# A change to a kernel

A Trainium2 kernel in raw Bass. Each change is traced through the code before it is run; then its result is given, and at the end why.

## The inputs

From the reference program:

~~~python
kernel_name = 'mk_recurrent_d1_jaxref_r4_aa4fe6'
_drawn_inputs = setup_inputs
def setup_inputs(seed: int=0):
    np.random.seed(seed)
    _w = jnp.asarray
    def _L0_attn_setup():
        import jax, jax.numpy as jnp
        import numpy as np
        D_MODEL = 512
        N_HEADS = 16
        SEQ_LEN = 512
        BATCH = 2
        BIAS_MAX = 8.0
        def alibi_bias(n_heads, seq_len, dtype):
            pos = jnp.arange(1 - seq_len, 1, dtype=dtype)
            m = jnp.arange(1, n_heads + 1, dtype=dtype) * (BIAS_MAX / n_heads)
            slopes = 1.0 / 2.0 ** m
            return pos[None, :] * slopes[:, None]
        key = jax.random.key(seed)
        k1, k2, k3 = jax.random.split(key, 3)
        s = 1.0 / np.sqrt(D_MODEL)
        x = jax.random.normal(k1, (BATCH, SEQ_LEN, D_MODEL), dtype=jnp.float32)
        Wqkv = jax.random.normal(k2, (3 * D_MODEL, D_MODEL), dtype=jnp.float32) * s
        b_qkv = jnp.zeros((3 * D_MODEL,), dtype=jnp.float32)
        Wout = jax.random.normal(k3, (D_MODEL, D_MODEL), dtype=jnp.float32) * s
        b_out = jnp.zeros((D_MODEL,), dtype=jnp.float32)
        return {'x': x, 'Wqkv': Wqkv, 'b_qkv': b_qkv, 'Wout': Wout, 'b_out': b_out}
    _L0_attn_in = _L0_attn_setup()
    def _L0_ffn_setup():
        import jax, jax.numpy as jnp
        import numpy as np
        DIM = 512
        HIDDEN = 2048
        NUM_EXPERTS = 2
        BATCH, SEQ = (4, 256)
        key = jax.random.key(seed)
        k1, k2, k3, k4 = jax.random.split(key, 4)
        x = jax.random.normal(k1, (BATCH, SEQ, DIM), dtype=jnp.float32)
        w_router = jax.random.normal(k2, (NUM_EXPERTS, DIM), dtype=jnp.float32) * (1.0 / np.sqrt(DIM))
        w_fc = jax.random.normal(k3, (NUM_EXPERTS, HIDDEN, DIM), dtype=jnp.float32) * (1.0 / np.sqrt(DIM))
        w_proj = jax.random.normal(k4, (NUM_EXPERTS, DIM, HIDDEN), dtype=jnp.float32) * (1.0 / np.sqrt(HIDDEN))
        return {'x': x, 'w_router': w_router, 'w_fc': w_fc, 'w_proj': w_proj}
    _L0_ffn_in = _L0_ffn_setup()
    _d = {'L0_attn_x': _L0_attn_in['x'], 'L0_attn_Wqkv': _L0_attn_in['Wqkv'], 'L0_attn_b_qkv': _L0_attn_in['b_qkv'], 'L0_attn_Wout': _L0_attn_in['Wout'], 'L0_attn_b_out': _L0_attn_in['b_out'], 'L0_ffn_w_router': _L0_ffn_in['w_router'], 'L0_ffn_w_fc': _L0_ffn_in['w_fc'], 'L0_ffn_w_proj': _L0_ffn_in['w_proj']}
    _x0 = _d['L0_attn_x']
    _d['L0_attn_x'] = jax.random.normal(jax.random.fold_in(jax.random.key(seed), 1), (8, 512, 512), dtype=_x0.dtype)
    del _x0
    return _d
def setup_inputs(seed=0):
    import zlib
    import numpy as np
    out = dict(_drawn_inputs(seed))
    spreads = {'L0_attn_b_qkv': (0.0, 0.1), 'L0_attn_b_out': (0.0, 0.1)}
    factors = {}
    for name, (base, spread) in spreads.items():
        noise = np.random.default_rng([zlib.crc32(name.encode()), seed]).standard_normal(out[name].shape)
        drawn = base * np.exp(spread * noise) if base else spread * noise
        out[name] = jnp.asarray(drawn.astype(out[name].dtype))
    for name, factor in factors.items():
        out[name] = (out[name] * factor).astype(out[name].dtype)
    return out
~~~

## The kernel

This version passes the check below. Parts that the changes do not touch are left out, as marked.

~~~python
import concourse.bass as bass
from concourse import mybir
from concourse.alu_op_type import AluOpType as ALU
from contextlib import ExitStack
import numpy as np
P = 128
B, S, D = 8, 512, 512
H, HD = 16, 32
TOK = B * S
KC = D // P
QB = S // P
HG = P // HD
NG = H // HG
# ... lines 14 to 16 left out
TT = 256
SLOTS = TOK // TT + 1
MROW = 8
MASK = -float(2 ** 40)
# ... lines 21 to 27 left out
AX = mybir.AxisListType
RMAX = bass.bass_isa.ReduceOp.max
C_ID, C_LT, C_BASE, C_F, C_TOK, C_NSL, C_SLOT = 0, 128, 256, 768, 772, 776, 792
C_N = C_SLOT + SLOTS
(X_SWQ, X_RPM, X_SWO, X_SWR, X_PA, X_PM, X_PAO, X_PAR, X_CK, X_CC, X_CS, X_CR, X_T0, X_T1,
 X_S1, X_S2, X_CY, X_PA1, X_PA2, X_N) = range(20)
def constants():
    c = np.zeros((P, C_N), np.float32)
    p = np.arange(P)
    c[:, C_ID:C_ID + P] = np.eye(P)
# ... lines 38 to 49 left out
def wait(eng, sem, value, apart=None):
# ... lines 51 to 53 left out
    if apart is not None and not isinstance(value, int):
        eng.sem_inc(apart, 1)
def within(n, lo, hi):
    return not isinstance(n, int) or lo <= n < hi
# ... lines 58 to 63 left out
JOBS = [("q", 0, 2), ("ctx", -1, 3), ("k", 0, 2), ("q", 0, 3), ("k", 0, 3),
# ... lines 65 to 74 left out
NJOB = len(JOBS)
ABANKS = 2
S_LEAD, M_LEAD, E_LEAD, N_LEAD = 4, 3, 2, 1
def job_exists(b, pos):
    return not isinstance(b, int) or 0 <= b + JOBS[pos][1] < B
def head_at(b, n):
    return (b, n) if 0 <= n < H else ((b + 1, n - H) if n >= H else (b - 1, n + H))
def attention_block(nc, ctx, io, sc, conf, esum, mall, eslot, eint, tint, ebase):
    with ExitStack() as mem:
        sb = lambda n, s, d: mem.enter_context(nc.sbuf_tensor(n, s, d))
        wqkv = sb("wqkv", [P, KC, 2, 3 * D], F16)
        pt = sb("pt", [P, 2, HG, CAUSAL], F32)
        pr = sb("pr", [P, HG, CAUSAL], F32)
        v = sb("v", [P, 2, QB, D], F32)
# ... lines 89 to 91 left out
        bout = sb("bout", [P, D], F32)
        cf = sb("cf", [P, S], F32)
        xin = sb("xin", [P, QB, D], F32)
        xn = sb("xn", [P, QB, D], F32)
# ... lines 96 to 99 left out
        so = sb("so", [P, QB, D], F32)
        wst = sb("wst", [P, 2048], F32)
        wout = sb("wout", [P, NG, 2, D], F16)
# ... lines 103 to 111 left out
        am = sb("am", [P, 8], F32)
        n0 = sb("n0", [P, 4], F32)
        n0i = sb("n0i", [P, 2], I32)
        tf = sb("tf", [P, SLOTS], F32)
# ... lines 116 to 122 stand in the diff
        half = sb("half", [P, QB], F32)
        rstd = sb("rstd", [P, 2, QB], F32)
        mn = sb("mn", [P, HG * QB], F32)
# ... lines 126 to 138 left out
        meta = sb("meta", [P, QB, MROW], F32)
        psA = [mem.enter_context(nc.psum_tensor(f"psA{i}", [P, 512], F32)) for i in range(ABANKS)]
        psS = [mem.enter_context(nc.psum_tensor(f"psS{i}", [P, 512], F32)) for i in range(3)]
# ... lines 142 to 148 stand in the diff
             "R_done R_part R2_done logits_read rank_read e_ready nd_ready rexp_done meta_ready m_in wmax_in wmax_done "
             "apart_dve apart_sp apart_pool dve_link wm_link pool_link meta_out routed scaled "
             "fam_turned fam_row fam_spread").split()
# ... lines 152 to 158 left out
    wq_f = wflat[:, 0:KC * 3 * D]
    wo_f = so
    def weight_parts():
        src = wq_f.rearrange("p (k w n) -> p k w n", k=KC, w=3)
        dst = [wqkv[:, :, a, :].rearrange("p k (w n) -> p k w n", w=3) for a in range(2)]
        for w, c in ((0, slice(0, P)), (None, None), (1, slice(0, P)), (0, slice(P, 2 * P)), (1, slice(P, 2 * P)),
                     (2, slice(0, D)), (0, slice(2 * P, D)), (1, slice(2 * P, D))):
            if w is None:
                yield wr[:, :, 0, :], wr[:, :, 1, :], wr_f[:].rearrange("p (k n) -> p k n", n=E), X_SWR
            else:
                yield dst[0][:, :, w, c], dst[1][:, :, w, c], src[:, :, w, c], X_SWQ
        for g in range(NG):
            yield wout[:, g, 0, :], wout[:, g, 1, :], wo_f[:, g, :], X_SWO
    def job_count(b, p):
        kind, db, i = JOBS[p]
        if kind in ("logits", "rank"):
            return s[kind + "_read"], b + db + 1
        n = (b + db) * QB + i
        if kind == "ctx":
            return s["ctx_staged"], n + 1
# ... lines 179 to 189 stand in the diff
        for i in range(QB):
            sp.dma_start(xin[:, i, :], io["x"][i * P:(i + 1) * P, :]).then_inc(x_in[i], 16)
            if i == 1:
                sp.dma_start(conf[:], io["const"]).then_inc(s["const_in"], 16)
        sp.dma_start(wr_f[:], io["wr"]).then_inc(s["wr_in"], 16)
        sp.dma_start(bqk[:], io["bqkv"]).then_inc(s["wr_in"], 16)
        for kc in range(KC):
            c = kc * 3 * D
            sp.dma_start(wq_f[:, c:c + 3 * D], io["wqkv"][:, c:c + 3 * D]).then_inc(wq_in[kc], 16)
        sp.dma_start(wo_f[:].rearrange("p g n -> p (g n)"), io["wout"]).then_inc(s["w_in"], 16)
        sp.dma_start(bout[:], io["bout"]).then_inc(s["bout_in"], 16)
        def stack(b, g):
# ... lines 202 to 204 left out
            par = g % 2
            for w, dst, parts in ((0, qs, (0, 1, 0, 1)), (1, ks, (0, 0, 1, 1))):
                wait(sp, s["qk_hi"], u * 2 + 1 + w, s["apart_sp"])
                wait(sp, s["qk_lo"], u * 2 + 1 + w, s["apart_sp"])
                wait(sp, stacked[w][par], (b * 2 + g // 2) * 64, s["apart_sp"])
                sp.dma_start(io["qk"][w, par].rearrange("a p n -> p a n"),
# ... lines 211 to 213 left out
                for r in range(4):
                    sp.dma_start(dst[r * HD:(r + 1) * HD, par, :, :],
                                 io["qk"][w, par, parts[r]].rearrange("(j d) n -> d j n", j=HG)
                                 ).then_inc(stacked[w][par], 16)
        def iteration(b, odd):
            if within(b, 0, B - 1):
                for i in range(QB):
                    wait(sp, s["xn_ready"], b * QB + i + 1, s["apart_sp"])
                    sp.dma_start(xin[:, i, :], io["x"][bass.ds((b + 1) * S + i * P, P), :]
# ... lines 223 to 251 left out
        ffn["sync"](sp, range(6, ffn["pieces"]))
        for i in range(QB):
            sp.wait_ge(s_out[i], 16 * (B + 1))
# ... lines 255 to 260 stand in the diff
                    bb, q = bb - 1, q + NJOB
                if isinstance(bb, int) and bb < -1:
                    break
                if job_exists(bb, q):
                    if JOBS[p] != ("q", 1, 0) or JOBS[q][0] != "x":
                        wait(pe, *job_count(bb, q))
                    break
                q -= ABANKS
            return psA[p % ABANKS]
        def products(ps, pairs, mid, done):
            for n, (a, x) in enumerate(pairs):
                if n == len(pairs) // 2:
                    mid()
                last = nc.tensor.matmul(ps, a, x, start=(n == 0), stop=(n == len(pairs) - 1))
            last.then_inc(done, 1)
        PARTS = ((0, 0), (1, 0), (0, 1))
        def job(b, odd, p, mid):
            kind, db, i = JOBS[p]
            batch, par = b + db, (odd + db) % 2
            if b == -1 and JOBS[p] in SPLIT_FOR:
                pe.wait_ge(s["w_split_lo"], SPLIT_FOR[JOBS[p]])
            if b == 0 and JOBS[p] in (("q", 0, 2), ("k", 0, 2)):
                pe.wait_ge(s["w_split_lo"], 7 + (kind == "k"))
            if b == 1 and (kind, i) == ("o", 0):
                pe.wait_ge(s["w_split_lo"], NSPLIT)
            if kind in ("q", "k"):
                if (kind, db, i) == ("q", 1, 0):
                    wait(pe, s["xT_lo"], (batch + 1) * QB)
                ps = bank(b, p)
                col = (kind == "k") * D + i * P
                products(ps[:], [(wqkv[:, kc, a, col:col + P], xT[:, par, x, kc, :])
                                 for x, a in PARTS for kc in range(KC)], mid, s["qk_done"])
            elif kind == "v":
                ps = bank(b, p)
                products(ps[:], [(xT[:, par, x, kc, i * P:(i + 1) * P], wqkv[:, kc, a, 2 * D:3 * D])
                                 for x, a in PARTS for kc in range(KC)], mid, s["V_done"])
            elif kind == "o":
# ... lines 298 to 306 left out
            elif kind == "logits":
                ps = bank(b, p)
                for t in range(QB):
                    products(ps[:, t * E:(t + 1) * E],
                             [(xT[:, par, x, kc, t * P:(t + 1) * P], wr[:, kc, a, :])
                              for x, a in PARTS for kc in range(KC)],
                             mid if t == QB - 1 else lambda: None,
                             s["R_done"] if t == QB - 1 else s["R_part"])
            elif kind == "rank":
# ... lines 316 to 320 left out
            else:
                ps = bank(b, p)
                mid()
                wait(pe, s["xn_ready"], batch * QB + i + 1)
                for kc in range(KC):
                    last = nc.tensor.transpose(ps[:, kc * P:(kc + 1) * P], xn[:, i, kc * P:(kc + 1) * P],
                                               conf[:, C_ID:C_ID + P])
                last.then_inc(s["xT_done"], 1)
        def scores(b, h):
            g, j = h // HG, h % HG
            par = g % 2
            n = (b * H + h) * QB
            if j == 0:
                for w in range(2):
                    wait(pe, stacked[w][par], (b * 2 + g // 2 + 1) * 64)
            for i in range(QB):
                if i != 1:
                    wait(pe, s["ttr_done"], n - QB + max(i, 1) + 1)
                nc.tensor.matmul(rows[i], qs[:, par, j, i * P:(i + 1) * P],
                                 ks[:, par, j, 0:(i + 1) * P], start=True, stop=True
                                 ).then_inc(s["S_done"], 1)
        def ptrans(b, g, j, r):
# ... lines 343 to 347 left out
            ps = psT[r]
# ... lines 349 to 353 left out
            for kb in kbs:
                for i in range(kb, QB):
                    o = SEG[kb] - SEG[kbs[0]] + (i - kb) * P
                    c = ROWOFF[i] + kb * P
                    last = nc.tensor.transpose(ps[:, o:o + P], pr[:, j, c:c + P],
                                               conf[:, C_ID:C_ID + P])
            last.then_inc(s["T_done"], 1)
        def pv(b, g, par, psC):
# ... lines 362 to 366 left out
            for kb in range(QB):
                w = S - kb * P
                for j in range(HG):
                    c = (g * HG + j) * HD
                    last = nc.tensor.matmul(
                        psC[j * HD:(j + 1) * HD, kb * P:S], v[:, par, kb, c:c + HD],
                        pt[:, g % 2, j, SEG[kb]:SEG[kb] + w], start=(kb == 0), stop=(kb == QB - 1))
            last.then_inc(s["PV_done"], 1)
        def iteration(b, odd):
            for step in range(H):
                g, j = step // HG, step % HG
                ptrans(b, g, j, 0)
                todo = [p for p in STEP[step] if job_exists(b, p) and JOBS[p][0] != "ctx"]
                def between():
                    ptrans(b, g, j, 1)
                if not todo:
                    between()
# ... lines 384 to 389 stand in the diff
                for p in STEP[step]:
                    if JOBS[p][0] == "ctx" and job_exists(b, p):
                        db = JOBS[p][1]
                        pv(b + db, JOBS[p][2], (odd + db) % 2, bank(b, p))
                if b == B - 1 and step == 12:
                    pe.wait_ge(s["wm_link"], 4 * B)
                    pe.wait_ge(s["O_evac"], (B - 1) * QB)
# ... lines 397 to 414 stand in the diff
        def read_out(kind, b, i, par, ps):
            if kind in ("q", "k"):
                w, n = int(kind == "k"), (b * NG + i) * 2
                wait(act, s["qk_done"], n + 1 + w)
                wait(act, s["qk_lo"], n - 1 + w)
                nc.scalar.activation(stage[:, w, :], ps[:], ACT.Identity,
                                     bias=bqs[:, w * NG + i:w * NG + i + 1],
                                     scale=cq[:, i:i + 1] if w == 0 else sc[:, X_CK:X_CK + 1]
                                     ).then_inc(s["qk_staged"], 1)
            elif kind == "ctx":
# ... lines 425 to 427 left out
                nc.scalar.activation(cf[:], ps[:], ACT.Identity, bias=bqs[:, 2 * NG + i:2 * NG + i + 1],
                                     scale=sc[:, X_CC:X_CC + 1]).then_inc(s["ctx_staged"], 1)
            elif kind == "x":
# ... lines 431 to 435 left out
                nc.scalar.activation(xT[:, par, 0, :, i * P:(i + 1) * P],
                                     ps[:].rearrange("p (k n) -> p k n", k=KC),
                                     ACT.Copy, scale=1024.0).then_inc(s["xT_hi"], 1)
            elif kind == "v":
# ... lines 440 to 442 left out
                nc.scalar.activation(v[:, par, i, :], ps[:], ACT.Copy,
                                     scale=2.0 ** -19).then_inc(s["V_out"], 1)
        def iteration(b, odd):
            more = within(b, -1, B - 1)
            for step in range(H):
# ... lines 448 to 455 stand in the diff
                    if not within(b, 0, B):
                        return
                    kbs = TJOBS[r]
# ... lines 459 to 463 left out
                    nc.scalar.activation(pt[:, g % 2, j, o:o + w], psT[r][:, 0:w], ACT.Copy
                                         ).then_inc(s["T_act"], 1)
                def exps(i):
# ... lines 467 to 473 left out
                    nc.scalar.activation(p_, p_, ACT.Exp, bias=mn[:, c:c + 1], scale=-1.0,
                                         accum_out=den[:, c:c + 1]).then_inc(s["exp_done"], 1)
                if j == (1 if b < B else 0):
                    for args in jobs(b, odd, step // HG * HG, ("ctx",)):
# ... lines 478 to 483 left out
                for args in jobs(b, odd, step):
# ... lines 485 to 487 left out
                    ffn["turn_hi"](act, 0, 0, 0)
                    ffn["split_hi"](act, range(0, 1))
                if (b, step) == (B, 0):
# ... lines 491 to 496 stand in the diff
        batches(act, iteration)
        ffn["scalar"](act)
    def att_vector(dve, ffn):
        n_setup = [0]
        def setup(ins):
            n_setup[0] += 1
            ins.then_inc(s["setup"], 1)
            dve.wait_ge(s["setup"], n_setup[0])
# ... lines 505 to 511 stand in the diff
        nc.vector.memset(am[:], 0.0)
        nc.vector.memset(meta[:], 0.0)
        setup(nc.vector.memset(t0[:], 0.0))
        x = lambda c, n=1: sc[:, c:c + n]
        ts = nc.vector.tensor_scalar
        def pow2(dst, src):
            setup(ts(dst.bitcast(I32), src.bitcast(I32), 0x7F800000, None, ALU.bitwise_and))
        def magnitudes(step):
            def largest(c, src, *arrived):
# ... lines 521 to 530 stand in the diff
                dve.wait_ge(s["largest"], 1)
                nc.vector.tensor_reduce(am[:, 0:1], am[:, 4:4 + KC], AX.X, ALU.max).then_inc(s["absmax"], 1)
        def low_parts(first, last):
            for n in range(first, last):
                hi, lo, src, c = list(weight_parts())[n]
                dve.wait_ge(s["w_split_hi"], n + 1)
# ... lines 537 to 553 stand in the diff
                ts(x(X_CR), x(X_PAR), 2.0 ** -24, None, ALU.mult)
                ts(bqs[:], bqk[:], x(X_RPM), None, ALU.mult)
                setup(ts(cq[:], conf[:, C_F:C_F + NG], x(X_T1), None, ALU.mult))
                ts(cq[:], cq[:], 2.0 ** -30, None, ALU.mult)
                setup(nc.vector.tensor_tensor(bqs[:, 0:NG], bqs[:, 0:NG], conf[:, C_F:C_F + NG], ALU.mult))
                ts(bqs[:, 0:NG], bqs[:, 0:NG], 2.0 ** -6, None, ALU.mult).then_inc(s["biases"], 1)
                low_parts(1, 5)
                nc.vector.tensor_copy(lt16[:], conf[:, C_LT:C_LT + P])
                setup(nc.vector.tensor_copy(tid[:], conf[:, C_TOK:C_TOK + QB]))
        def prepare_late(step):
            if step == 8:
                low_parts(5, 6)
            if step == 9:
                setup(ts(x(X_T0), x(X_PM), x(X_PM), 2.0 ** -22, ALU.mult, ALU.mult))
# ... lines 568 to 593 stand in the diff
                setup(ts(n0[:, 0:1], esum[:, 0:1], -1.0, float(TOK), ALU.mult, ALU.add))
                setup(ts(n0[:, 0:1], n0[:, 0:1], float(TOK - 1), None, ALU.min))
                setup(nc.vector.tensor_copy(n0i[:, 0:1], n0[:, 0:1]))
                setup(ts(n0i[:, 1:2], n0i[:, 0:1], P, None, ALU.bitwise_and))
            if part == 1:
                setup(ts(n0i[:, 0:1], n0i[:, 0:1], TOK - P, None, ALU.bitwise_and))
                setup(nc.vector.tensor_copy(n0[:, 1:3], n0i[:]))
                setup(ts(eslot[:], conf[:, C_SLOT:C_SLOT + SLOTS], n0[:, 0:1], None, ALU.is_gt))
                setup(ts(eslot[:, LAST:SLOTS], n0[:, 2:3], 1.0 / P, None, ALU.mult))
            if part == 2:
                setup(ts(n0[:, 3:4], n0[:, 1:2], -1.0, float(TOK - P), ALU.mult, ALU.add))
                setup(ts(tf[:], eslot[:], n0[:, 2:3], -1.0, ALU.mult, ALU.mult))
                setup(nc.vector.tensor_tensor(tf[:], tf[:], conf[:, C_SLOT:C_SLOT + SLOTS], ALU.add))
                setup(ts(tint[:], tf[:], 1.0 / P, -1.0, ALU.mult, ALU.add))
            if part == 3:
                setup(ts(tf[:, 0:1], eslot[:, LAST:SLOTS], n0[:, 3:4], n0[:, 1:2], ALU.mult, ALU.add))
# ... lines 610 to 612 left out
                ts(ebase[:, 1:2], eslot[:, 0:1], -2.0 * HC, 2.0 * HC, ALU.mult, ALU.add).then_inc(s["routed"], 1)
                dve.wait_ge(s["routed"], 1)
        def weight_row():
            dve.wait_ge(s["fam_turned"], 1)
            setup(nc.vector.tensor_reduce(fam[0:2, 3:4], psA[0][0:2, 0:P], AX.X, ALU.max))
            setup(ts(fam[0:2, 3:4], fam[0:2, 3:4], 1e-9, None, ALU.max))
            ts(famd[:], conf[0:2, C_ID:C_ID + 2], fam[0:2, 3:4], None, ALU.mult).then_inc(s["fam_row"], 1)
        def weight_scales():
            dve.wait_ge(s["fam_spread"], 1)
            setup(ts(x(X_PA1, 2).bitcast(I32), psA[0][:, 0:2].bitcast(I32), 0x7F800000, None, ALU.bitwise_and))
            setup(nc.vector.reciprocal(x(X_S1, 2), x(X_PA1, 2)))
# ... lines 624 to 628 left out
        def iteration(b, odd):
            nxt, par = b + 1, 1 - odd
# ... lines 631 to 636 left out
            def ln_stats(i):
                wait(dve, x_in[i], (nxt + 1) * 16)
                link(nc.vector.bn_stats(stat[:, i, :], xin[:, i, :]))
                nc.vector.bn_aggr(mv[:, i, :], stat[:, i, :]).then_inc(s["ln_stats"], 1)
# ... lines 641 to 645 left out
            def last_low():
                dve.wait_ge(s["ctx_hi"], NU)
                nc.vector.tensor_tensor(cx[:, NG - 1, 1, :], cf[:], cx[:, NG - 1, 0, :],
                                        ALU.subtract).then_inc(s["ctx_lo"], 1)
            def ln_apply(i):
                if i == 0:
                    wait(dve, s["rstd_ready"], nxt + 1)
                wait(dve, s["xT_done"], b * QB + i + 1)
                nc.vector.tensor_scalar(xn[:, i, :], xin[:, i, :], mv[:, i, 0:1], rstd[:, par, i:i + 1],
                                        ALU.subtract, ALU.mult).then_inc(s["xn_ready"], 1)
            def read_out(kind, bj, i, pj, ps):
                if kind == "x":
                    wait(dve, s["xT_hi"], bj * QB + i + 1)
                    nc.vector.scalar_tensor_tensor(
                        out=xT[:, pj, 1, :, i * P:(i + 1) * P],
                        in0=ps[:].rearrange("p (k n) -> p k n", k=KC), scalar=1024.0,
                        in1=xT[:, pj, 0, :, i * P:(i + 1) * P], op0=ALU.mult, op1=ALU.subtract
                    ).then_inc(s["xT_lo"], 1)
                elif kind == "o":
                    wait(dve, s["O_done"], bj * QB + i + 2)
                    wait(dve, s_out[i], (bj + 1) * 16)
                    nc.vector.scalar_tensor_tensor(
                        out=so[:, i, :], in0=ps[:], scalar=x(X_CS),
# ... lines 669 to 674 stand in the diff
                    w, n = int(kind == "k"), (bj * NG + i) * 2
                    wait(dve, s["qk_staged"], n + 1 + w)
                    wait(dve, stored[w], (bj * NG + i) * 16)
# ... lines 678 to 685 left out
            def choose_rest():
                dve.wait_ge(s["logits_read"], nxt + 1)
                link(nc.vector.tensor_tensor(dl[:], lg[:, :, 1], lg[:, :, 0], ALU.subtract))
# ... lines 689 to 693 left out
                for i in range(1, QB):
                    link(nc.vector.tensor_tensor(epre[:, i + 1:i + 2], epre[:, i:i + 1], ef[:, i:i + 1],
                                                 ALU.add))
                nc.vector.memset(t0[:, 0:1], 0.0).then_inc(s["e_ready"], 1)
            def place(psK):
# ... lines 699 to 701 left out
                nc.vector.tensor_scalar(rk[:], psK, esum[:, 0:1], None, ALU.add
# ... lines 703 to 705 left out
                link(nc.vector.tensor_tensor(t0[:], tid[:], rk[:, 0:QB], ALU.subtract))
                link(ts(t1[:], tid[:], -1.0, float(TOK - 1), ALU.mult, ALU.add))
                link(nc.vector.tensor_tensor(t1[:], t1[:], ef[:, 0:QB], ALU.mult))
                link(nc.vector.tensor_tensor(t0[:], t0[:], t1[:], ALU.add))
                nc.vector.tensor_copy(pos[:], t0[:])
                nc.vector.tensor_copy(meta[:, :, 0], tid[:])
                link(ts(t1[:], ex[:], 1.0, None, ALU.add))
                nc.vector.tensor_copy(meta[:, :, 2], ef[:, 0:QB])
                nc.vector.tensor_copy(meta[:, :, 3], mv[:, :, 0])
                nc.vector.tensor_copy(meta[:, :, 4], rstd[:, par, :])
                link(nc.vector.reciprocal(meta[:, :, 1], t1[:]))
                link(ts(tid[:], tid[:], float(S), None, ALU.add))
                nc.vector.memset(rk[:, 0:1], 0.0).then_inc(s["meta_ready"], 1)
# ... lines 719 to 726 stand in the diff
                    if not within(b, 0, B):
                        return
                    kbs = TJOBS[r]
# ... lines 730 to 734 left out
                    nc.vector.tensor_copy(pt[:, g % 2, j, o:o + w], psT[r][:, 0:w]
                                          ).then_inc(s["T_dve"], 1)
                def masked(i):
# ... lines 738 to 744 left out
                    nc.vector.tensor_tensor_reduce(
                        out=pr[:, h % HG, ROWOFF[i]:ROWOFF[i] + w], in0=rows[i],
                        in1=base[:, S - w:S], scale=nsl[:, h:h + 1], scalar=3e38,
                        op0=ALU.add, op1=ALU.min, accum_out=mn[:, c:c + 1]).then_inc(s["ttr_done"], 1)
                rb, rh = head_at(b, step + N_LEAD)
                if within(rb, 0, B):
# ... lines 751 to 753 left out
                    nc.vector.reciprocal(rden[:, c:c + QB], den[:, c:c + QB]).then_inc(s["rden_done"], 1)
# ... lines 755 to 762 left out
                if more and step < 2:
                    ln_stats(2 * step)
                    ln_stats(2 * step + 1)
# ... lines 766 to 772 stand in the diff
                if b == 0:
                    out_weights(step)
                if more and b >= 0 and 3 <= step < 7:
                    ln_apply(step - 3)
                at = WMAX_AT if b < B - 1 else WMAX_LAST
                if within(b, 0, B) and step in at:
# ... lines 779 to 781 left out
                    nc.vector.tensor_reduce(fam[:, 2:3], wst[:, lo:lo + 2048 // 2], AX.X, ALU.max,
                                            apply_absolute_value=True).then_inc(s["wmax_done"], 1)
# ... lines 784 to 810 left out
    def att_gpsimd(pool, ffn):
        def context_low(pb, pg):
            if within(pb, 0, B):
                wait(pool, s["ctx_hi"], pb * NG + pg + 1)
                nc.gpsimd.tensor_tensor(cx[:, pg, 1, :], cf[:], cx[:, pg, 0, :], ALU.subtract
                                        ).then_inc(s["ctx_lo"], 1)
        def iteration(b, odd):
            nxt, par = b + 1, 1 - odd
# ... lines 819 to 828 stand in the diff
                    for i in range(QB):
                        c = (rh % HG) * QB + i
                        p_ = pr[:, rh % HG, ROWOFF[i]:ROWOFF[i] + (i + 1) * P]
                        nc.gpsimd.tensor_scalar(p_, p_, rden[:, c:c + 1], 32768.0, ALU.mult, ALU.mult
                                                ).then_inc(s["norm_done"], 1)
                if more and step == 2:
                    wait(pool, s["ln_stats"], (nxt + 1) * QB, s["apart_pool"])
                    wait(pool, s["meta_ready"], nxt - 1, s["apart_pool"])
                    nc.gpsimd.tensor_scalar(veps[:], mv[:, :, 1], 1e-5, 1.0, ALU.add, ALU.mult
                                            ).then_inc(s["pool_link"], 1)
# ... lines 839 to 853 stand in the diff
                    w = int(kind == "k")
                    wait(pool, s["qk_hi"], (bj * NG + i) * 2 + 1 + w, s["apart_pool"])
                    nc.gpsimd.tensor_tensor(pre[:, w, 1, :], stage[:, w, :], pre[:, w, 0, :],
                                            ALU.subtract).then_inc(s["qk_lo"], 1)
# ... lines 858 to 875 left out
def turned_at(n, c, what):
    if n < 0:
        return
    at = {(0, 0): (1, 0), (2, 0): (1, 1), (2, 1): (1, 0), (4, 1): (1, 1),
          (4, 0): (2, 0), (6, 0): (2, 1), (5, 1): (2, 0), (7, 1): (2, 1)}.get((c, what))
    if at is None:
        return
    m = n + at[0]
    if (m < BY_DMA if at[0] == 1 else m >= BY_DMA) and m < SLOTS and at[1] < halves(m):
        yield m, at[1]
def halves(n):
    return 1 if n == SLOTS - 1 else TT // P
def ffn_block(nc, ctx, io, sc, conf, mall, eslot, eint, tint, ebase, rec, gidx, att, s_out, stored):
    sb = lambda n, s, d: ctx.enter_context(nc.sbuf_tensor(n, s, d))
    sem = lambda n: ctx.enter_context(nc.semaphore(n))
# ... lines 891 to 893 left out
    HP, RING = 1024, 4
    wf = sb("wf", [P, E, NP, 2, 2048], F16)
    xg = sb("xg", [P, 4, NH, D], F32)
    wstage = sb("wstage", [P, RING, HP], F32)
    xT = sb("xT2", [P, 2, 2, KC, TT], F16)
    xn = sb("xn2", [P, D], F32)
    sg = sb("sg", [P, 2, NH, D], F32)
# ... lines 901 to 903 left out
    z = sb("z", [P, NH, D], F32)
    gt = sb("gt", [P, NH, D], F32)
# ... lines 906 to 915 left out
    w_in = [sem(f"wf_in{i}") for i in range(RING)]
# ... lines 917 to 930 left out
    arrival = {h: k + 1 for k, h in enumerate(order)}
# ... lines 932 to 937 left out
    def load(sp, due):
# ... lines 939 to 945 left out
        for k in due:
# ... lines 947 to 950 left out
            sp.dma_start(wstage[:, k % RING, :], io["wf"][bass.ds(stored_as[n // 2 // NP] + n // 2 % NP, 1), :, c:c + HP]
                         .rearrange("o p n -> (o p) n")).then_inc(w_in[k % RING], 16)
    def turn(sp):
        for n in range(BY_DMA, SLOTS):
            for h in range(halves(n)):
# ... lines 956 to 958 left out
                for x in range(2):
                    for kc in range(KC):
                        sp.dma_start_transpose(xT[:, n % 2, x, kc, h * P:(h + 1) * P],
                                               xs[:, h, x, kc * P:(kc + 1) * P]).then_inc(turned_in[h], 16)
    def rows_turned(eng, n, h):
        eng.wait_ge(turned_in[h], (n - BY_DMA + 1) * 2 * KC * 16)
    def xtrans(pe, n, h):
# ... lines 966 to 970 left out
        for kc in range(KC):
            last = nc.tensor.transpose(psX[h][:, kc * P:(kc + 1) * P], xn[:, kc * P:(kc + 1) * P],
                                       conf[:, C_ID:C_ID + P])
        last.then_inc(s["X_done"], 1)
    def ffn_tensor(pe):
# ... lines 976 to 979 left out
        def up(n, r, c, e):
# ... lines 981 to 990 left out
            for k in range(2):
                col = (2 * (c % 2) + k) * P
                m = 0
                for hl, parts in ((0, (0, 1)), (1, (0,))):
                    for kc in range(KC):
                        for x in parts:
                            last = nc.tensor.matmul(psF[c % 2][:, k * TT:k * TT + tn],
                                                    w(e, 2 * hc, hl, kc * 512 + col, P), xT[:, r % 2, x, kc, 0:tn],
                                                    start=(m == 0), stop=(m == 3 * KC - 1))
                            m += 1
            last.then_inc(s["F_done"], 1)
        def down(n, r, c, e):
# ... lines 1003 to 1010 left out
            for k in range(2):
                q = 2 * (c % 2) + k
                for m, (x, hl) in enumerate(((0, 0), (1, 0), (0, 1))):
                    for h in range(halves(n)):
                        last = nc.tensor.matmul(psY[r % 2][h][:], aT[:, c % 4, x, k, h * P:(h + 1) * P],
# ... lines 1016 to 1018 left out
            last.then_inc(s["Y_done"], 1)
# ... lines 1020 to 1035 left out
    def split_hi(act, due):
        for k in due:
# ... lines 1038 to 1045 left out
            act.wait_ge(w_in[k % RING], (k // RING + 1) * 16)
            c = X_S1 + q % 2
            nc.scalar.activation(wf[:, e, q, 0, h:h + HP], wstage[:, k % RING, :], ACT.Copy,
                                 scale=sc[:, c:c + 1]).then_inc(s["ws_hi"], 1)
    def turn_hi(act, n, h, r):
# ... lines 1051 to 1053 left out
        if n >= BY_DMA:
# ... lines 1055 to 1059 left out
            nc.scalar.activation(xs[:, h, 0, :], xn[:], ACT.Copy, scale=1024.0).then_inc(s["X_hi"], 1)
# ... lines 1061 to 1064 left out
        nc.scalar.activation(xT[:, r % 2, 0, :, h * P:(h + 1) * P],
                             psX[h][:].rearrange("p (k n) -> p k n", k=KC), ACT.Copy, scale=1024.0
                             ).then_inc(s["X_hi"], 1)
    def ffn_scalar(act):
        def relu(n, c):
# ... lines 1070 to 1072 left out
            nc.scalar.activation(part(rl[:, c % 2, :], n), part(psF[c % 2][:], n), ACT.Relu, scale=2.0 ** -28
# ... lines 1074 to 1080 left out
        def step(n, r):
            for c in range(GR):
# ... lines 1083 to 1091 left out
                if c == 0 and within(n - 1, 0, SLOTS):
                    for h in range(halves(n - 1)):
                        wait(act, s["z_ready"], (n - 1) * NH + h + 1)
                        nc.scalar.activation(gt[:, h, :], z[:, h, :], ACT.Tanh, scale=0.5
# ... lines 1096 to 1098 left out
    ts = nc.vector.tensor_scalar
# ... lines 1100 to 1103 left out
    def split_lo(dve, due):
        for k in due:
# ... lines 1106 to 1108 left out
            stt(out=wf[:, e, q, 1, h:h + HP], in0=wstage[:, k % RING, :], scalar=sc[:, c:c + 1],
                in1=wf[:, e, q, 0, h:h + HP], op0=ALU.mult, op1=ALU.subtract).then_inc(s["ws_lo"], 1)
    def fetch(dve, n, r):
        tile = dve.value_load(tint[0:1, bass.ds(n, 1)], min_val=0, max_val=TOK // P - halves(n))
        src = mall[:, bass.ds(tile, halves(n)), :].rearrange("p h c -> p (h c)")
        nc.vector.tensor_copy(rec[:, r % 4, 0:halves(n) * MROW], src)
        nc.vector.tensor_copy(gidx[:, r % 4, 0:halves(n)], src.rearrange("p (h c) -> p h c", c=MROW)[:, :, 0]
                              ).then_inc(s["idx_ready"], 1)
    def norm(dve, n, h, r):
# ... lines 1118 to 1126 left out
        ts(xn[:], xg[:, r1, h, :], rec[:, r1, h * MROW + 3:h * MROW + 4],
           rec[:, r1, h * MROW + 4:h * MROW + 5], ALU.subtract, ALU.mult).then_inc(s["ln_done"], 1)
    def turn_lo(dve, n, h, r):
        wait(dve, s["X_hi"], n * NH + h + 1)
        if n >= BY_DMA:
            stt(out=xs[:, h, 1, :], in0=xn[:], scalar=1024.0, in1=xs[:, h, 0, :],
                op0=ALU.mult, op1=ALU.subtract).then_inc(s["X_lo"], 1)
            return
        stt(out=xT[:, r % 2, 1, :, h * P:(h + 1) * P],
            in0=psX[h][:].rearrange("p (k n) -> p k n", k=KC), scalar=1024.0,
            in1=xT[:, r % 2, 0, :, h * P:(h + 1) * P],
            op0=ALU.mult, op1=ALU.subtract).then_inc(s["X_lo"], 1)
    def ffn_vector(dve):
        def total(n, c):
# ... lines 1141 to 1144 left out
            nc.vector.scalar_tensor_tensor(out=part(a[:, c % 2, :], n), in0=part(psF[c % 2][:], n),
                                           scalar=2.0 ** -28, in1=part(rl[:, c % 2, :], n),
                                           op0=ALU.mult, op1=ALU.add
                                           ).then_inc(s["f_sum"], 1)
        def alo(n, c):
# ... lines 1150 to 1152 left out
            tt(aT[:, c % 4, 1, :, 0:tn], part(a[:, c % 2, :], n), aT[:, c % 4, 0, :, 0:tn], ALU.subtract).then_inc(s["U_lo"], 1)
        def step(n, r):
# ... lines 1155 to 1162 left out
            for c in range(GR):
# ... lines 1164 to 1178 left out
                if done and c == 0:
# ... lines 1180 to 1183 left out
                    link(ts(miss[:], field(2), eslot[:, bass.ds(n - 1, 1)], float(OOB), ALU.not_equal, ALU.mult))
                    link(tt(oidx[:], miss[:], field(0), ALU.add))
                if done and c == 1:
                    for h in range(halves(n - 1)):
                        wait(dve, s["g_tanh"], (n - 1) * NH + h + 1)
                        link(stt(out=z[:, h, :], in0=gt[:, h, :], scalar=1.0, in1=sg[:, rm % 2, h, :],
                                 op0=ALU.add, op1=ALU.mult))
                        stt(out=z[:, h, :], in0=z[:, h, :], scalar=0.5, in1=xg[:, rm, h, :],
                            op0=ALU.mult, op1=ALU.add).then_inc(s["o_ready"], 1)
# ... lines 1193 to 1199 left out
    def gather(dst, src, n, r, sm, which):
        for h in which:
            nc.gpsimd.indirect_dma_start(
                out=dst[:, h, :], out_offset=None, in_=src,
# ... lines 1204 to 1237 left out
def build(nc, x, wqkv, bqkv, wout, bout, wr, wf, const, out):
# ... lines 1239 to 1243 left out
    with ExitStack() as ctx:
        sc = ctx.enter_context(nc.sbuf_tensor("sc", [P, X_N], F32))
        conf = ctx.enter_context(nc.sbuf_tensor("conf", [P, C_N], F32))
        esum = ctx.enter_context(nc.sbuf_tensor("esum", [P, 1], F32))
        mall = ctx.enter_context(nc.sbuf_tensor("mall", [P, TOK // P, MROW], F32))
# ... lines 1249 to 1259 left out
        def _(sp):
            att_sync(sp, ffn)
        @block.tensor
        def _(pe):
            att_tensor(pe, ffn)
        @block.scalar
        def _(act):
            att_scalar(act, ffn)
        @block.vector
        def _(dve):
            att_vector(dve, ffn)
        @block.gpsimd
        def _(pool):
# ... lines 1273 to 1299 left out
~~~

## The check

Each version is built for the chip and then run in the instruction-level simulator with its race detector on. The run must end, and the outputs must be finite and agree with the reference within bounds. A version can fail by a data race, a semaphore race, a deadlock, NaN or inf, wrong values, a read of memory that it has not written, or a refusal by the build. The simulator fills memory that was never written with NaN and refuses most reads of bytes that still belong to an earlier tile. The race detector takes semaphore waits and drains, with what follows from them, as order. Queue order serves between TensorE's matmuls and transposes, except in the row-tile case below; on another engine it does not order a compute instruction's write after an earlier compute instruction's read, whatever the distance. It also counts as data races, when nothing orders them, two engines on one PSUM bank and 32-partition quadrant, reads included; two matmuls from different row tiles of one tiling mode into one bank and quadrant; and two Pool instructions in which different Q7 cores both read or both write the same 16 partitions, the cores being counted from each operand's start partition. A wait on an engine's compute instruction covers its earlier compute instructions. Most reads of SBUF or PSUM bytes last written under another tensor's name are refused, padding included.

## Change 1, to the kernel above

~~~diff
--- before.py
+++ after.py
@@ -116,7 +116,10 @@
         amr = sb("amr", [P, 8], F32)
         fam = sb("fam", [P, 4], F32)
         famd = sb("famd", [2, 2], F32)
-        ones2 = sb("ones2", [2, P], F32)
+        ones4 = sb("ones4", [4, P], F32)
+        amx = sb("amx", [4, 2], F32)
+        amd = sb("amd", [4, 4], F32)
+        nmr = sb("nmr", [P, QB], F32)
         stat = sb("stat", [P, QB, 6], F32)
         mv = sb("mv", [P, QB, 2], F32)
         veps = sb("veps", [P, QB], F32)
@@ -142,7 +145,7 @@
         psT = [mem.enter_context(nc.psum_tensor(f"psT{i}", [P, 512], F32)) for i in range(3)]
     rows = [psS[0][:, 0:P], psS[0][:, P:3 * P], psS[1][:, 0:3 * P], psS[2][:, 0:4 * P]]
     sem = lambda n: ctx.enter_context(nc.semaphore(n))
-    names = ("const_in w_in wr_in bout_in largest absmax allmax scales biases w_split_hi w_split_lo setup "
+    names = ("const_in w_in wr_in bout_in largest absmax nmr_ready am_turned am_row am_spread scales biases w_split_hi w_split_lo setup "
              "ln_stats rstd_ready xn_ready xT_done xT_hi xT_lo V_done V_out "
              "qk_done qk_staged qk_hi qk_lo S_done ttr_done exp_done rden_done norm_done "
              "T_done T_act T_dve PV_done ctx_staged ctx_hi ctx_lo O_done O_evac "
@@ -179,11 +182,14 @@
         if kind in ("q", "k"):
             return s["qk_staged"], n * 2 + 1 + (kind == "k")
         return s[{"o": "O_evac", "x": "xT_lo", "v": "V_out"}[kind]], n + 1
+    def first_rows(b, p):
+        kind, _, i = JOBS[p]
+        return psT[i - 2] if b == -1 and kind == "x" and i >= 2 else None
     def jobs(b, odd, step, kinds=("q", "k", "v", "x", "o", "logits", "rank")):
         for p in STEP[step]:
             kind, db, i = JOBS[p]
             if job_exists(b, p) and kind in kinds:
-                yield kind, b + db, i, (odd + db) % 2, psA[p % ABANKS]
+                yield kind, b + db, i, (odd + db) % 2, first_rows(b, p) or psA[p % ABANKS]
     def att_sync(sp, ffn):
         for i in range(QB):
             sp.sem_inc(s_out[i], 16)
@@ -255,6 +261,8 @@
         ffn["turn"](sp)
     def att_tensor(pe, ffn):
         def bank(b, p):
+            if first_rows(b, p) is not None:
+                return first_rows(b, p)
             bb, q = b, p - ABANKS
             while True:
                 if q < 0:
@@ -384,6 +392,13 @@
                 for n, p in enumerate(todo):
                     job(b, odd, p, between if n == 0 else lambda: None)
                 ptrans(b, g, j, 2)
+                if b == -1 and step == 7:
+                    turn_maxima(slice(0, 4), 1)
+                    spread_maxima(4, 1)
+                if b == -1 and step == 10:
+                    turn_maxima(slice(2, 3), 2)
+                if b == -1 and step == 12:
+                    spread_maxima(1, 2)
                 hb, h = head_at(b, step + S_LEAD)
                 if within(hb, 0, B):
                     scores(hb, h)
@@ -397,18 +412,28 @@
                     nc.tensor.transpose(psA[0][0:2, 0:P], fam[:, 0:2], conf[:, C_ID:C_ID + P]).then_inc(s["fam_turned"], 1)
                 if b == B - 1 and step == 13:
                     pe.wait_ge(s["fam_row"], 1)
-                    nc.tensor.matmul(psA[0][:, 0:2], ones2[:], famd[:], start=True, stop=True
+                    nc.tensor.matmul(psA[0][:, 0:2], ones4[0:2, :], famd[:], start=True, stop=True
                                      ).then_inc(s["fam_spread"], 1)
                 if (b, step) in ((B - 1, 14), (B, 0)):
                     ffn["xtrans"](pe, 0, int(b == B))
+        def turn_maxima(cols, n):
+            pe.wait_ge(s["absmax"], n)
+            nc.tensor.transpose(psT[2][0:cols.stop - cols.start, 0:P], am[:, cols], conf[:, C_ID:C_ID + P]
+                                ).then_inc(s["am_turned"], 1)
+        def spread_maxima(k, n):
+            pe.wait_ge(s["am_row"], n)
+            nc.tensor.matmul(psT[2][:, 0:k], ones4[0:k, :], amd[0:k, 0:k], start=True, stop=True
+                             ).then_inc(s["am_spread"], 1)
         pe.sem_inc(s["O_done"], 1)
         pe.wait_ge(s["const_in"], 16)
         batches(pe, iteration)
         ffn["tensor"](pe)
     def att_scalar(act, ffn):
         def prepare(first, last):
-            act.wait_ge(s["scales"], 2 if first >= 8 else 1)
-            for hi, _, src, c in list(weight_parts())[first:last]:
+            act.wait_ge(s["scales"], 3 if first >= 8 else 1)
+            for n, (hi, _, src, c) in list(enumerate(weight_parts()))[first:last]:
+                if n == 1:
+                    act.wait_ge(s["scales"], 2)
                 nc.scalar.activation(hi, src, ACT.Copy, scale=sc[:, c:c + 1]).then_inc(s["w_split_hi"], 1)
             if first == 0:
                 act.wait_ge(s["biases"], 1)
@@ -448,8 +473,6 @@
                 g, j = step // HG, step % HG
                 if b == -1 and step in (8, 10, 12):
                     prepare(*{8: (0, 6), 10: (6, 7), 12: (7, 8)}[step])
-                if b == 0 and step in (12, 13, 14):
-                    prepare(*{12: (8, 10), 13: (10, 11), 14: (11, 12)}[step])
                 hd = b * H + step
                 hb, h = head_at(b, step + E_LEAD)
                 def turned(r):
@@ -491,6 +514,13 @@
                     ffn["split_hi"](act, range(1, 3))
                     ffn["turn_hi"](act, 0, 1, 0)
                     ffn["split_hi"](act, range(3, 6))
+                if b == -1 and 3 <= step < 6:
+                    for i in {3: (0, 1), 4: (2,), 5: (3,)}[step]:
+                        act.wait_ge(s["nmr_ready"], 1)
+                        nc.scalar.activation(xn[:, i, :], xin[:, i, :], ACT.Identity, bias=nmr[:, i:i + 1],
+                                             scale=rstd[:, 0, i:i + 1]).then_inc(s["xn_ready"], 1)
+                if b == 0 and step in (8, 12):
+                    prepare(step // 2 + 4, step // 2 + 6)
                 if more and step == 12:
                     wait(act, s["nd_ready"], b + 2)
                     nc.scalar.activation(ex[:], nd[:], ACT.Exp).then_inc(s["rexp_done"], 1)
@@ -505,7 +535,7 @@
         nc.vector.memset(half[:], -0.5)
         nc.vector.memset(esum[:], 0.0)
         nc.vector.memset(fam[:], 0.0)
-        nc.vector.memset(ones2[:], 1.0)
+        nc.vector.memset(ones4[:], 1.0)
         nc.vector.memset(ones16[:], 1.0)
         nc.vector.memset(e16[:], 0.0)
         nc.vector.memset(epre[:], 0.0)
@@ -521,10 +551,10 @@
                 for sm, value in arrived:
                     dve.wait_ge(sm, value)
                 nc.vector.tensor_reduce(am[:, c:c + 1], src, AX.X, ALU.max, apply_absolute_value=True)
-            if step == 1:
+            if step == 3:
                 largest(1, bqk[:, :], (s["wr_in"], 32))
                 largest(3, wr_f[:, :])
-            for kc in {2: (0, 1), 3: (2,), 4: (3,)}.get(step, ()):
+            for kc in {2: (0,), 1: (1,), 3: (2,), 4: (3,)}.get(step, ()):
                 largest(4 + kc, wq_f[:, kc * 3 * D:(kc + 1) * 3 * D], (wq_in[kc], 16))
             if step == 4:
                 nc.vector.memset(t1[:], 0.0).then_inc(s["largest"], 1)
@@ -537,17 +567,25 @@
                 nc.vector.scalar_tensor_tensor(out=lo, in0=src, scalar=x(c), in1=hi, op0=ALU.mult,
                                                op1=ALU.subtract).then_inc(s["w_split_lo"], 1)
         def prepare(step):
+            if step == 5:
+                dve.wait_ge(s["const_in"], 16)
+                dve.wait_ge(s["am_turned"], 1)
+                setup(nc.vector.tensor_reduce(amx[:, 0:1], psT[2][0:4, 0:P], AX.X, ALU.max))
+                ts(amd[:], conf[0:4, C_ID:C_ID + 4], amx[:, 0:1], None, ALU.mult).then_inc(s["am_row"], 1)
             if step == 6:
-                dve.wait_ge(s["allmax"], 1)
-                setup(ts(amr[:, 0:4], amr[:, 0:4], 1e-9, None, ALU.max))
-                setup(ts(amr[:, 1:2], amr[:, 0:1], float(D), amr[:, 1:2], ALU.mult, ALU.add))
-                pow2(x(X_PA, 4), amr[:, 0:4])
-                setup(nc.vector.reciprocal(x(X_SWQ, 4), x(X_PA, 4)))
-                ts(x(X_SWQ, 4), x(X_SWQ, 4), 2.0 ** 14, None, ALU.mult).then_inc(s["scales"], 1)
+                dve.wait_ge(s["am_spread"], 1)
+                setup(ts(amr[:, 0:4], psT[2][:, 0:4], 1e-9, None, ALU.max))
+                pow2(x(X_PA), amr[:, 0:1])
+                setup(nc.vector.reciprocal(x(X_SWQ), x(X_PA)))
+                ts(x(X_SWQ), x(X_SWQ), 2.0 ** 14, None, ALU.mult).then_inc(s["scales"], 1)
                 dve.wait_ge(s["scales"], 1)
             if step == 8:
                 low_parts(0, 1)
-                dve.wait_ge(s["const_in"], 16)
+                setup(ts(amr[:, 1:2], amr[:, 0:1], float(D), amr[:, 1:2], ALU.mult, ALU.add))
+                pow2(x(X_PM, 3), amr[:, 1:4])
+                setup(nc.vector.reciprocal(x(X_RPM, 3), x(X_PM, 3)))
+                ts(x(X_RPM, 3), x(X_RPM, 3), 2.0 ** 14, None, ALU.mult).then_inc(s["scales"], 1)
+                dve.wait_ge(s["scales"], 2)
                 setup(ts(x(X_T1), x(X_RPM), x(X_PA), None, ALU.mult))
                 ts(x(X_CK), x(X_T1), 2.0 ** -24, None, ALU.mult)
                 ts(x(X_CC), x(X_T1), 2.0 ** -20, None, ALU.mult)
@@ -568,26 +606,25 @@
                 setup(ts(nsl[:], conf[:, C_NSL:C_NSL + H], x(X_T0), None, ALU.mult))
                 setup(nc.vector.reciprocal(x(X_T0), x(X_T0)))
                 setup(ts(base[:], conf[:, C_BASE:C_BASE + S], x(X_T0), None, ALU.mult))
-            if step in (11, 13):
-                low_parts(step // 2 + 1, step // 2 + 2)
-        def out_weights(step):
-            if step == 8:
-                dve.wait_ge(s["w_in"], 16)
-                nc.vector.tensor_reduce(am[:, 2:3], wo_f[:].rearrange("p g n -> p (g n)"), AX.X, ALU.max,
-                                        apply_absolute_value=True).then_inc(s["absmax"], 1)
-            if step == 10:
-                dve.wait_ge(s["allmax"], 2)
-                setup(ts(amr[:, 2:3], amr[:, 2:3], 1e-9, None, ALU.max))
+            if step == 11:
+                dve.wait_ge(s["am_turned"], 2)
+                nc.vector.tensor_reduce(amd[0:1, 0:1], psT[2][0:1, 0:P], AX.X, ALU.max).then_inc(s["am_row"], 1)
+                low_parts(6, 7)
+            if step == 13:
+                dve.wait_ge(s["am_spread"], 2)
+                setup(ts(amr[:, 2:3], psT[2][:, 0:1], 1e-9, None, ALU.max))
                 pow2(x(X_PAO), amr[:, 2:3])
                 setup(nc.vector.reciprocal(x(X_SWO), x(X_PAO)))
                 ts(x(X_SWO), x(X_SWO), 2.0 ** 14, None, ALU.mult).then_inc(s["scales"], 1)
-                dve.wait_ge(s["scales"], 2)
+                dve.wait_ge(s["scales"], 3)
                 setup(ts(x(X_CS), x(X_PM), x(X_PAO), 2.0 ** -28, ALU.mult, ALU.mult))
                 dve.wait_ge(s["bout_in"], 16)
+                low_parts(7, 8)
+        def out_weights(step):
+            if step == 8:
+                low_parts(8, 10)
             if step == 12:
-                low_parts(8, 10)
-            if step in (13, 14):
-                low_parts(step - 3, step - 2)
+                low_parts(10, 12)
         def route(part):
             LAST = SLOTS - 1
             if part == 0:
@@ -669,6 +706,11 @@
                         in1=bout[:], op0=ALU.mult, op1=ALU.add).then_inc(s["O_evac"], 1)
                 elif kind == "logits":
                     choose(ps[:, 0:QB * E])
+                    if b == -1:
+                        dve.wait_ge(s["w_in"], 16)
+                        nc.vector.tensor_reduce(am[:, 2:3], wo_f[:].rearrange("p g n -> p (g n)"), AX.X, ALU.max,
+                                                apply_absolute_value=True).then_inc(s["absmax"], 1)
+                        prepare_late(9)
                 elif kind == "rank":
                     place(ps[:, 0:QB + 1])
                 else:
@@ -719,8 +761,14 @@
             for step in range(H):
                 g, j = step // HG, step % HG
                 if b == -1:
-                    magnitudes(step)
+                    if step != 1:
+                        magnitudes(step)
                     prepare(step)
+                    if step == 2:
+                        dve.wait_ge(s["rstd_ready"], 1)
+                        nc.vector.scalar_tensor_tensor(out=nmr[:], in0=mv[:, :, 0], scalar=-1.0, in1=rstd[:, par, :],
+                                                       op0=ALU.mult, op1=ALU.mult).then_inc(s["nmr_ready"], 1)
+                        magnitudes(1)
                 hd = b * H + step
                 hb, h = head_at(b, step + M_LEAD)
                 def turned(r):
@@ -766,7 +814,7 @@
                 for args in jobs(b, odd, step, ("q", "k", "x", "o", "logits", "rank")):
                     read_out(*args)
                 turned(2)
-                if b == -1:
+                if b == -1 and step != 9:
                     prepare_late(step)
                     if step == 10:
                         choose_rest()
@@ -819,10 +867,6 @@
             more = within(b, -1, B - 1)
             for step in range(H):
                 g, j = step // HG, step % HG
-                if b == -1 and step == 4:
-                    pool.wait_ge(s["absmax"], 1)
-                    nc.gpsimd.partition_all_reduce(amr[:, 0:4], am[:, 0:4], P, RMAX
-                                                   ).then_inc(s["allmax"], 1)
                 rb, rh = head_at(b, step + N_LEAD)
                 if within(rb, 0, B):
                     wait(pool, s["rden_done"], rb * H + rh + 1, s["apart_pool"])
@@ -839,15 +883,6 @@
                     wait(pool, s["pool_link"], nxt + 1, s["apart_pool"])
                     nc.gpsimd.tensor_tensor(rstd[:, par, :], veps[:], half[:], ALU.pow
                                             ).then_inc(s["rstd_ready"], 1)
-                if b == -1 and step == 2:
-                    pool.wait_ge(s["rstd_ready"], 1)
-                    for i in range(QB):
-                        nc.gpsimd.tensor_scalar(xn[:, i, :], xin[:, i, :], mv[:, i, 0:1], rstd[:, par, i:i + 1],
-                                                ALU.subtract, ALU.mult).then_inc(s["xn_ready"], 1)
-                if b == 0 and step == 9:
-                    pool.wait_ge(s["absmax"], 2)
-                    nc.gpsimd.partition_all_reduce(amr[:, 2:3], am[:, 2:3], P, RMAX
-                                                   ).then_inc(s["allmax"], 1)
                 if step == 1 and b < B:
                     context_low(b - 1, NG - 1)
                 for kind, bj, i, _, _ in jobs(b, odd, step, ("q", "k")):
~~~

### Trace

**Step 1, the hunks.**
- Tensors: `ones2` becomes `ones4` [4,P]; new `amx`, `amd`, `nmr`.
- Semaphores: `allmax` goes; `nmr_ready`, `am_turned`, `am_row`, `am_spread` come.
- `first_rows`: at b = -1, x jobs 2 and 3 use psT[0] and psT[1], in `jobs` and `bank`.
- PE: `turn_maxima`/`spread_maxima` on psT[2] at steps 7, 10, 12 of b = -1; the fam matmul reads `ones4[0:2, :]`.
- ACT: `scales` thresholds 1, 2, 3; output-weight splits move to b = 0 steps 8 and 12; ACT makes batch 0's `xn` at steps 3 to 5.
- DVE: `magnitudes` reshuffled; scales computed in three stages; `wo_f` maximum moved into the logits read-out; `nmr` made at step 2.
- Pool: both all-reduces and the batch-0 `xn` loop removed.

**Step 2, DVE and Pool at steps 0 to 2.** Does `dve.wait_ge(s["rstd_ready"], 1)` at step 2 get its increment? DVE issues `ln_stats(0..3)` in steps 0 and 1. Pool at step 2 waits `ln_stats` >= 4 and `meta_ready` >= -1, then produces `rstd`. Yes. `nmr` is -mean·rstd on [P,4] operands, with `mv` ordered through Pool's wait. `magnitudes(1)` then runs inside step 2, and the step-1 call is skipped by `step != 1`, so columns 4 to 7 are each filled once (kc 0 and 1 in step 2, kc 2 in step 3, kc 3 in step 4). Columns 1 and 3 are filled in step 3. All precede `absmax`.

The removed Pool wait on `rstd_ready` also ordered the `veps` read before its rewrite at b = 0. That rewrite waits `ln_stats` >= 8, whose DVE producers follow DVE's own `rstd_ready` wait, so the order survives.

**Step 3, `xn` on ACT.** The result is xin·rstd + (-mean·rstd), the affine ACTIVATE form the Trainium skill's ScalarE page gives, with [P,1] operands. `rstd[:, 0, ...]` must equal DVE's `par`; the x jobs of batch 0 use `(odd + 1) % 2`, and b = -1 being odd gives 0. The `batches` body is left out, but parity 0 for batch 0 is the consistent reading.

Could ACT meet an x read-out before making its `xn`? At b >= 0, DVE does `ln_apply(i)` at step 3+i after that step's read-outs, and reading x job i needs that very `xn`. So in the shared STEP table x job i sits at step 4+i or later. ACT makes 0 and 1 at step 3, 2 at step 4, 3 at step 5. Each precedes its read-out.

`xn_ready` goes 1..4 from ACT, then on from DVE at b = 0. DVE has by then waited `w_split_hi` from ACT's step 8, after all four increments, so increments do not mix. SP's overwrite `xin[:, i, :]` waits `xn_ready`, which covers ACT's read; DVE's earlier read is behind `nmr_ready`.

**Step 4, does DVE's wait at step 5 deadlock with PE?** DVE `prepare(5)` waits `am_turned` 1, which PE gives at the end of step 7. PE in steps 0 to 7 of b = -1, up to that transpose, must need nothing DVE gives later than step 4. Only db = 1 jobs exist; any weight job waits for splits that ACT and DVE start at step 8, and its read-out below step 8 would already block. So only x jobs remain. Jobs 2 and 3 return psT at once with no bank wait; for jobs 0 and 1, `bank` finds no earlier existing job unless the two share parity. Their positions in JOBS are left out; the printed lines show no shared bank. ACT's `xT_hi` does not depend on DVE. The chain runs: `absmax` 1 (DVE step 4), transpose, `am_row` 1 (step 5), matmul, `am_spread` 1 (step 6).

**Step 5, psT[2] by bank.** Transpose, DVE reduce, matmul (waits `am_row` 1, after the reduce), DVE `ts(amr...)` (waits `am_spread` 1). At step 10 PE rewrites it after `absmax` 2, a later DVE instruction than the step-6 read. The reduce into `amd[0:1, 0:1]` waits `am_turned` 2; the matmul waits `am_row` 2; step 13 waits `am_spread` 2. Engines alternate under a wait every time. `amd`'s rewrite follows `am_spread` 1, hence PE's read.

First real `ptrans` on psT[2], for head 0 at b = 0, consumes `pr` after normalisation, which depends on DVE's step-15 reciprocal, after the step-13 PSUM read. The `ptrans` guard lines are left out.

**Step 6, psT[0] and psT[1].** ACT reads after `xT_done`, DVE after `xT_hi`. The ("q",1,0) job waits `xT_lo` >= 4, so PE has both reads behind it before any `ptrans`. For a later psA job whose predecessor was x3, `job_count` asks for `xT_lo` 4, which also covers x0 and x1.

**Step 7, operands and values.** `am[:, 0:4]` is [128,4]; its transpose fills [4,128]. `amx` is its row maximum; identity times `amx` gives a diagonal; ones [4,128] transposed times it puts each maximum on every partition, adding exact zeros. Column 2 of `am` was memset to 0. For n = 2, K = 1 and N = 1 give one column. `ones4` is memset before `am_row`, so written. PSUM reads are fp32, one per instruction; no Pool operand lies in PSUM. `conf` is waited at DVE step 5 and at PE's start.

**Step 8, scales.** Step 6 makes X_PA and X_SWQ (slots 4 and 0). Step 8 makes PM, PAO, PAR (5 to 7) and RPM, SWO, SWR (1 to 3) from `amr[:, 1:4]`, a provisional SWO among them. ACT part 0 needs `scales` 1; DVE's `low_parts(0, 1)` waits that split, then raises `scales` to 2; ACT's n == 1 waits 2. No cycle: `biases` comes before `low_parts(1, 5)`. Step 13 replaces PAO and SWO; ACT reads SWO only after `scales` 3.

**Step 9, logits and output weights.** `choose_rest` at step 10 waits `logits_read` 1, so batch 0's logits are read before that, and `prepare_late(9)` runs there once; the `step != 9` guard removes the duplicate. PE's step 10 then sees `absmax` 2. The `am[:, 2:3]` write follows `am_turned` 1. At step 11 `low_parts(6, 7)` needs ACT's step 10; at step 13 `low_parts(7, 8)` needs step 12.

At b = 0, `prepare(step // 2 + 4, step // 2 + 6)` gives (8,10) and (10,12), matching DVE's `low_parts`. DVE's read-outs of the step come before `out_weights`, so ACT's jobs in that step are not held by it; at step 12 ACT's splits precede its `nd_ready` wait. `so` aliases `wo_f`, and is first written at b = 1, after PE waited `w_split_lo` NSPLIT.

**Step 10, weighing.** No fault is found. Growth in space is some tens of bytes per partition. The riskiest access is psT[2], shared by PE and DVE across two rounds; `pe.wait_ge(s["absmax"], n)` with n = 2 closes its reuse. The remaining doubt is the left-out job table, on which step 4's x0/x1 banks rest. The forecast is a pass.

Verdict before the run: it passes the check (chance of passing: 80 in 100).

### Result

The version passed the check. It also gave the right result on a Trainium2 chip.

## Why change 1 passed

A near version read memory that it had not written, or went out of bounds:

~~~text
RuntimeError: Attempt to read data for sbuf tensor sc (id: 6) accessed memory that's partially uninitialized
~~~

From that version to this one:

~~~diff
--- before.py
+++ after.py
@@ -583,6 +583,5 @@
                 low_parts(0, 1)
                 setup(ts(amr[:, 1:2], amr[:, 0:1], float(D), amr[:, 1:2], ALU.mult, ALU.add))
-                pow2(x(X_PM), amr[:, 1:2])
-                pow2(x(X_PAR), amr[:, 3:4])
+                pow2(x(X_PM, 3), amr[:, 1:4])
                 setup(nc.vector.reciprocal(x(X_RPM, 3), x(X_PM, 3)))
                 ts(x(X_RPM, 3), x(X_RPM, 3), 2.0 ** 14, None, ALU.mult).then_inc(s["scales"], 1)
~~~

The tightest place is the second stage of scales at step 8. `setup(nc.vector.reciprocal(x(X_RPM, 3), x(X_PM, 3)))` reads three columns of `sc`: X_PM, X_PAO and X_PAR, slots 5, 6 and 7. The line before it, `pow2(x(X_PM, 3), amr[:, 1:4])`, writes the same three.

The near version wrote X_PM and X_PAR separately and left X_PAO out. Its real value comes only at step 13, so the reciprocal met one unwritten column, and the run refused a read of `sc` as "partially uninitialized". The message names the tensor; the column follows from the differing lines. The deciding rule is the check's: for most reads, this reciprocal's included, bytes must be written before the read.

The source of the widened write is also filled. `am[:, 2:3]` is zero from `nc.vector.memset(am[:], 0.0)`, the first round spreads four maxima, and `setup(ts(amr[:, 0:4], psT[2][:, 0:4], 1e-9, None, ALU.max))` makes `amr` column 2 positive, so the reciprocal is finite.

That X_SWO is provisional. ACT's output-weight splits wait for `scales` 3, raised after step 13 has rewritten X_PAO and X_SWO. The kernel before the change wrote all four with `pow2(x(X_PA, 4), amr[:, 0:4])`.

The trace in hindsight. Step 8 decided it, with step 7: slots 5 to 7 are written before the reciprocal, X_SWO is provisional, and column 2 of `am` starts at zero. The final step ranks psT[2] as riskiest, while the near version failed in `sc`; the trace had closed that place, though without naming the 1e-9 clamp that keeps the provisional value finite. One sentence of step 4 is too wide: it says that ACT's `xT_hi` does not depend on DVE, but ACT makes batch 0's `xn` only after `nmr_ready`, which DVE gives at step 2. That comes before DVE's wait at step 5, so the step's conclusion stands. Steps 3, 4 and 9 lean on left-out lines: the body of `batches`, the JOBS and STEP tables, and where `logits_read` is raised. Step 5 leaves the `ptrans` guard unseen. The pass settles, for these runs, the doubt about the banks of x jobs 0 and 1 and about parity 0; the chip run gave the right result as well.

To carry over. When a change splits one wide computation of scales into stages, list the columns each multi-column read covers and find a writer for every one before it, placeholders included; then check that users of a placeholder wait for its final value.
